# A change to a kernel

A Trainium2 kernel in Tile for eight cores. Each change is traced through the code before it is run; then its result is given, and at the end why.

## The inputs

From the reference program:

~~~python
kernel_name = 'mk_metaformer_d1_conv_nhwc512_r4_25d84a'
~~~

The reference program's inputs, by name, type and shape, before any split over the cores:

~~~text
x: bfloat16 [16, 16, 48, 128]
L0_conv_Wq: bfloat16 [128, 128]
L0_conv_Wk: bfloat16 [128, 128]
L0_conv_Wv: bfloat16 [128, 128]
L0_conv_Wo: bfloat16 [128, 128]
L0_conv_rel_pos_bias: bfloat16 [95, 8]
L0_conv_particle_rel_pos_bias: bfloat16 [31, 8]
L0_ffn_Wg: bfloat16 [128, 8]
L0_ffn_W1: bfloat16 [8, 128, 512]
L0_ffn_b1: bfloat16 [8, 512]
L0_ffn_W2: bfloat16 [8, 512, 128]
L0_ffn_b2: bfloat16 [8, 128]
~~~

## The kernel

This version passes the check below. Parts that the changes do not touch are left out, as marked.

~~~python
import math
import concourse.bass as bass
import concourse.tile as tile
from concourse import mybir
from concourse.masks import make_identity
BF = mybir.dt.bfloat16
F32 = mybir.dt.float32
ALU = mybir.AluOpType
ACTF = mybir.ActivationFunctionType
NB = 2
T, N, C = 48, 16, 128
L = T * N
TL, TG = 6, 8
NI = 12
MASK = -1.0e30
def input_shard_spec():
    return {"x": (("core_a", "core_b", "hbm"), None, None, None)}
def kernel(tc: tile.TileContext, ins: dict, outs: list) -> None:
    nc = tc.nc
    x, out = ins["x"], outs[0]
    Wq, Wk, Wv, Wo = (ins["L0_conv_" + n] for n in ("Wq", "Wk", "Wv", "Wo"))
    rel, prel = ins["L0_conv_rel_pos_bias"], ins["L0_conv_particle_rel_pos_bias"]
    Wg, W1, b1, W2, b2 = (ins["L0_ffn_" + n] for n in ("Wg", "W1", "b1", "W2", "b2"))
    from contextlib import ExitStack
    with ExitStack() as ctx:
        const = ctx.enter_context(tc.sbuf_pool(name="const", bufs=1))
        work = ctx.enter_context(tc.sbuf_pool(name="work", bufs=2))
        ppool = ctx.enter_context(tc.sbuf_pool(name="ppool", bufs=5))
        hpool = ctx.enter_context(tc.sbuf_pool(name="hpool", bufs=3))
        ps_big = ctx.enter_context(tc.psum_pool(name="ps_big", bufs=2))
        ps_acc = ctx.enter_context(tc.psum_pool(name="ps_acc", bufs=1))
        ps_m = ctx.enter_context(tc.psum_pool(name="ps_m", bufs=1))
        m_count = [0]
        ET = mybir.EngineType
        ctx.enter_context(tc.manual_schedule(engines={ET.PE, ET.Activation, ET.DVE, ET.Pool}))
        def m_tile(shape, dtype, name):
            m_count[0] += 1
            return ps_m.tile(shape, dtype, name=name, tag=f"m{m_count[0] % 2}")
        X = const.tile([128, NB, L], BF, name="X")
        def load_x(eng, b):
            eng.dma_start(out=X[:, b, :], in_=x[b].rearrange("n (tg tl) c -> tg n (tl c)", tl=TL))
        wq = const.tile([128, 128], BF, name="wq")
        wk = const.tile([128, 128], BF, name="wk")
        wv = const.tile([128, 128], BF, name="wv")
        Tt = const.tile([128, T, 8], BF, name="Tt")
        Pt = const.tile([128, N, 8], BF, name="Pt")
        ra, pa = rel[:, :], prel[:, :]
        def load_tables(eng, h0):
            eng.dma_start(out=Tt[h0 + 16:h0 + 64].rearrange("p t h -> p (t h)"),
                          in_=bass.AP(ra.tensor, ra.offset, [[8, 48], [1, 384]]))
            eng.dma_start(out=Pt[h0:h0 + 16].rearrange("p t h -> p (t h)"),
                          in_=bass.AP(pa.tensor, pa.offset, [[8, 16], [1, 128]]))
        warm = const.tile([128, 512], BF, name="warm")
# ... lines 54 to 63 left out
        woa = const.tile([128, 2, 128], BF, name="woa")
        wg = const.tile([128, 8], BF, name="wg")
        b2r = const.tile([8, 128], BF, name="b2r")
        w1 = const.tile([128, 8, 512], BF, name="w1")
        w1raw = const.tile([128, 8, 512], BF, name="w1raw")
        w1last = const.tile([128, 8, 512], BF, name="w1last")
        w2 = const.tile([128, 32, 128], BF, name="w2")
        w1f = w1[:].rearrange("p e f -> p (e f)")
        def late_loads():
            for a in range(4):
                nc.sync.dma_start(out=woa[32 * a:32 * a + 16, :, :],
                                  in_=Wo[:, :].rearrange("(g a e) c -> a e g c", g=2, a=4)[a])
            nc.sync.dma_start(out=wg[:], in_=Wg[:, :])
            nc.sync.dma_start(out=b2r[:], in_=b2[:, :])
            wl = W1[:, 127, :]
            nc.sync.dma_start(out=w1last[:], in_=bass.AP(wl.tensor, wl.offset, [[0, 128], [128 * 512, 8], [1, 512]]))
            for e in range(0, 8, 4):
                nc.sync.dma_start(out=w1raw[:, e:e + 4, :], in_=W1[e:e + 4].rearrange("e d f -> d e f"))
            for e in range(0, 8, 4):
                nc.sync.dma_start(out=w2[:, 4 * e:4 * e + 16, :],
                                  in_=W2[e:e + 4].rearrange("e (i p) d -> p (e i) d", p=128))
        eps1 = const.tile([128, 1], F32, name="eps1")
        mhalf = const.tile([128, 6], F32, name="mhalf")
        ebase = const.tile([128, 6], F32, name="ebase")
        Et = const.tile([128, T], BF, name="Et")
        En = const.tile([128, N], BF, name="En")
        maskc = const.tile([128, 4], F32, name="maskc")
        sel4 = const.tile([128, 4], BF, name="sel4")
        onec = const.tile([128, 1], BF, name="onec")
# ... lines 93 to 97 left out
        ident = const.tile([128, 128], BF, name="ident")
        def half_consts(h0):
            hs = slice(h0, h0 + 64)
            nc.gpsimd.affine_select(out=Et[hs], in_=Et[hs], pattern=[[1, T]],
                                    compare_op=ALU.is_equal, fill=0.0, base=-63, channel_multiplier=1)
            nc.gpsimd.affine_select(out=En[hs], in_=En[hs], pattern=[[1, N]],
                                    compare_op=ALU.is_equal, fill=0.0, base=-15, channel_multiplier=1)
        def head_mask(h0):
            m = maskc[h0:h0 + 64]
            nc.gpsimd.affine_select(out=m, in_=m, pattern=[[-16, 4]],
                                    compare_op=ALU.is_ge, fill=0.0, base=0, channel_multiplier=1)
            nc.gpsimd.affine_select(out=m, in_=m, pattern=[[16, 4]],
                                    compare_op=ALU.is_ge, fill=0.0, base=15, channel_multiplier=-1)
        def causal(h0):
            hs = slice(h0, h0 + 64)
            nc.gpsimd.affine_select(out=Tt[hs], in_=Tt[hs], pattern=[[-1, T], [0, 8]],
                                    compare_op=ALU.is_ge, fill=MASK, base=63, channel_multiplier=-1)
        QA = [[const.tile([128, L], BF, name=f"qa{b}{g}") for g in range(2)] for b in range(NB)]
        KB = [[const.tile([128, 4, NI, 64], BF, name=f"kb{b}{g}") for g in range(2)] for b in range(NB)]
        VB = [const.tile([128, NI, 4, 64], BF, name=f"vb{b}") for b in range(NB)]
        qrows = [slice(0, 64), slice(64, 128)]
        brows = [slice(64, 128), slice(0, 64)]
        def onehot_rows(copy, g):
            r = brows[g]
            copy(out=QA[0][g][r].rearrange("p (t n) -> p t n", n=N),
                 in_=Et[r].unsqueeze(2).broadcast_to([64, T, N]))
            r = slice(r.start, r.start + 16)
            copy(out=QA[0][g][r].rearrange("p (t n) -> p t n", n=N),
                 in_=En[r].unsqueeze(1).broadcast_to([16, T, N]))
        def bias_rows(eng, g, i0, ni):
            r = brows[g]
            eng.tensor_tensor(
                out=KB[0][g][r, :, i0:i0 + ni, :].rearrange("p a i (tl n) -> p a (i tl) n", n=N),
                in0=Tt[r, 4 * i0:4 * (i0 + ni), 4 * g:4 * g + 4].rearrange("p t a -> p a t").unsqueeze(3).broadcast_to([64, 4, 4 * ni, N]),
                in1=Pt[r, :, 4 * g:4 * g + 4].rearrange("p n a -> p a n").unsqueeze(2).broadcast_to([64, 4, 4 * ni, N]),
                op=ALU.add)
        def vb_static(b, eng):
            eng.memset(VB[b][:], 0.0)
            for a2 in range(2):
                eng.memset(VB[b][64 * a2:64 * a2 + 64, :, :, 32 * a2 + 16:32 * a2 + 17], 1.0)
        def ln_stats(src, tg):
            st = work.tile([128, TL, 6], F32, name="st", tag="st" + tg)
            mv = work.tile([128, TL, 2], F32, name="mv", tag="mv" + tg)
            for tl in range(TL):
                nc.vector.bn_stats(out=st[:, tl, :], in_=src[:, tl, :])
            for tl in range(TL):
                nc.vector.bn_aggr(out=mv[:, tl, :], in_=st[:, tl, :])
            return mv
        def ln_rstd(mv, eps, tg):
            rs = work.tile([128, TL], F32, name="rs", tag="rs" + tg)
            ve = work.tile([128, TL], F32, name="ve", tag="ve" + tg)
            nc.vector.tensor_scalar(out=ve[:], in0=mv[:, :, 1], scalar1=eps, scalar2=None, op0=ALU.add)
            nc.gpsimd.tensor_tensor(out=rs[:], in0=ve[:], in1=mhalf[:], op=ALU.pow)
            return rs
        def ln_apply(src, dst, mv, rs):
            for tl in range(TL):
                nc.vector.tensor_scalar(out=dst[:, tl, :], in0=src[:, tl, :], scalar1=mv[:, tl, 0:1],
                                        scalar2=rs[:, tl:tl + 1], op0=ALU.subtract, op1=ALU.mult)
        def x_tok(b):
            return X[:, b, :].rearrange("p (tl c) -> p tl c", c=C)
        XT = [const.tile([128, L], BF, name=f"XT{b}") for b in range(NB)]
        kT = [const.tile([128, L], BF, name=f"kT{b}") for b in range(NB)]
        def make_xt(b, xn, after=None):
            pt = m_tile([128, TL, 128], BF, "pt")
            for tl in range(TL):
                nc.tensor.transpose(pt[:, tl, :], xn[:, tl, :], ident[:])
            if after is not None:
                after()
            for h in range(2):
                nc.vector.tensor_copy(
                    XT[b][:].rearrange("c (tg tl n) -> c tl tg n", tl=TL, n=N)[:, :, 4 * h:4 * h + 4],
                    pt[:].rearrange("c tl (tg n) -> c tl tg n", n=N)[:, :, 4 * h:4 * h + 4])
        def proj(b, w, h):
            p = m_tile([128, 384], F32, "pj")
            nc.tensor.matmul(p[:], lhsT=w[:], rhs=XT[b][:, 384 * h:384 * h + 384], start=True, stop=True)
            return p
        def k_out(b, p, h, c0=0, c1=384):
            nc.vector.tensor_copy(kT[b][:, 384 * h + c0:384 * h + c1], p[:, c0:c1])
        def q_out(b, p, h, g, eng):
            r = qrows[g]
            o, i = QA[b][g][r, 384 * h:384 * h + 384], p[r]
            if eng is nc.scalar:
                nc.scalar.mul(out=o, in_=i, mul=0.25)
            else:
                nc.vector.tensor_scalar(out=o, in0=i, scalar1=0.25, scalar2=None, op0=ALU.mult)
        def k_blocks(b, g, i0, ni, engs=None):
            r = qrows[g]
            for ua in range(4):
                eng = engs[ua] if engs else nc.vector
                eng.tensor_scalar(out=KB[b][g][r, ua, i0:i0 + ni, :],
                                  in0=kT[b][r, 64 * i0:64 * (i0 + ni)].rearrange("p (i k) -> p i k", k=64),
                                  scalar1=maskc[r, ua:ua + 1], scalar2=None, op0=ALU.mult)
        def v_proj(b, i0):
            pv = m_tile([128, 6, 4, 16], F32, "pv")
            for i in range(6):
                for a2 in range(2):
                    nc.tensor.matmul(pv[64 * a2:64 * a2 + 64, i], lhsT=XT[b][:, 64 * (i0 + i):64 * (i0 + i) + 64],
                                     rhs=wv[:].rearrange("c (p a e) -> c a p e", a=2, e=16)[:, a2],
                                     start=(i == 0), stop=(i == 5), skip_group_check=True)
            for a2 in range(2):
                r = slice(64 * a2, 64 * a2 + 64)
                nc.vector.tensor_copy(VB[b][r, i0:i0 + 6, :, 32 * a2:32 * a2 + 16], pv[r])
        last_exp = [None]
        NOSYNC = mybir.DependencyInfo(mybir.DependencyClass.NoSync, mybir.DependencyReason.DATA)
# ... lines 202 to 214 left out
        for t0 in range(0, total, 1024):
# ... lines 216 to 227 left out
        def s_step(b, g, tile_):
            t0, w, mine, _ = tile_
            S = ps_big.tile([128, 1024], F32, name="S", tag="big")
            P = ppool.tile([128, 1024], BF, name="P")
            for (p, n, i, u, q) in mine:
                for a2 in range(2):
                    rows = slice(64 * a2, 64 * a2 + 64)
                    nc.tensor.matmul(S[rows, p - t0:p - t0 + n], lhsT=KB[b][g][:, 2 * u + a2, i, :],
                                     rhs=QA[b][g][:, q:q + n], start=True, stop=True)
            last_exp[0] = nc.scalar.activation(out=P[:, :w], in_=S[:, :w], func=ACTF.Exp)
            return P
        def av_step(b, g, tile_, P, accs):
            t0, w, _, av = tile_
            for pc in av:
                p, n, i, u, q = pc
                hi = q >= 512
                q0 = q - 512 * hi
                nc.tensor.matmul(accs[hi][64 * u:64 * u + 64, q0:q0 + n], lhsT=VB[b][:, i, 2 * g + u, :],
                                 rhs=P[:, p - t0:p - t0 + n], start=first_k[(u, hi)] is pc,
                                 stop=last_k[(u, hi)] is pc, skip_group_check=True)
        YS = [[const.tile([128, L], BF, name=f"ys{b}{g}") for g in range(2)] for b in range(NB)]
        def attention_stream(order, stages):
            slots = [(b, g, j) for (b, g) in order for j in range(len(ptiles))]
            accs = {}
            pend = []
            acc1 = ps_acc.tile([128, 512], F32, name="acc1", tag="acc1")
            def flush():
                b, g, j, P = pend.pop(0)
                if j == 0:
                    accs[(b, g)] = [ps_acc.tile([128, 512], F32, name="acc0", tag="acc0"),
                                    acc1[:, 256 * g:256 * g + 256]]
                a = accs[(b, g)]
                av_step(b, g, ptiles[j], P, a)
                if j == lo_end:
                    nc.vector.tensor_copy(YS[b][g][:, 0:512], a[0][:])
                if j == len(ptiles) - 1:
                    nc.vector.tensor_copy(YS[b][g][:, 512:768], a[1])
            for k, (b, g, j) in enumerate(slots):
                P = s_step(b, g, ptiles[j])
                pend.append((b, g, j, P))
                if len(pend) > 2:
                    flush()
                for f in stages.get(k, ()):
                    f()
            while pend:
                flush()
        flag = const.tile([1, 1], mybir.dt.int32, name="flag")
        okc = const.tile([128, NB], F32, name="okc")
        okb = const.tile([128, NB], BF, name="okb")
        SAFE = float(NB * 48 * 128)
        def check(b, lt):
            lf = lt[:].rearrange("p g j a -> p (g j a)")
            ge = work.tile([128, 48], F32, name="ge")
            nc.vector.tensor_scalar(out=ge[:], in0=lf, scalar1=1e-25, scalar2=None, op0=ALU.is_ge)
            ok = work.tile([128, 48], F32, name="ok")
            nc.vector.scalar_tensor_tensor(out=ok[:], in0=lf, scalar=1e30, in1=ge[:],
                                           op0=ALU.is_le, op1=ALU.mult, accum_out=okc[:, b:b + 1])
            nc.vector.tensor_copy(okb[:, b:b + 1], okc[:, b:b + 1])
        def count_bad():
            pc = m_tile([1, 1], F32, "pc")
            for b in range(NB):
                nc.tensor.matmul(pc[:], lhsT=okb[:, b:b + 1], rhs=onec[:], start=(b == 0), stop=(b == NB - 1))
            nc.vector.tensor_scalar(out=flag[:], in0=pc[:], scalar1=-1.0, scalar2=SAFE, op0=ALU.mult, op1=ALU.add)
        selh = const.tile([4, 4, 64], BF, name="selh")
        def make_selh():
            nc.gpsimd.memset(selh[:], 1.0)
            nc.gpsimd.affine_select(out=selh[:], in_=selh[:], pattern=[[-1, 4], [0, 64]], compare_op=ALU.is_equal,
                                    fill=0.0, base=0, channel_multiplier=1)
        def attention_with_max(b):
            for g in range(2):
                mx = const.tile([128, 6, 4], F32, name="mx", tag="mx")
                nc.vector.memset(mx[:], -3.0e38)
                with tc.For_i(0, NI, 1) as i:
                    for j in range(6):
# ... lines 302 to 305 left out
                        m1 = work.tile([128, 4], F32, name="m1")
                        nc.vector.tensor_reduce(out=m1[:], in_=sp[:], axis=mybir.AxisListType.X, op=ALU.max)
                        nc.vector.tensor_tensor(out=mx[:, j, :], in0=mx[:, j, :], in1=m1[:], op=ALU.max)
                nm = work.tile([128, 6, 4], BF, name="nm")
# ... lines 310 to 313 left out
                nmt = const.tile([4, L], BF, name="nmt", tag="nmt")
                nc.vector.tensor_copy(nmt[:], pn[:])
                ya = const.tile([128, L], F32, name="ya", tag="ya")
                nc.vector.memset(ya[:], 0.0)
                with tc.For_i(0, NI, 1) as i:
                    kbi = work.tile([128, 4, 64], BF, name="kbi")
                    nc.vector.tensor_copy(kbi[:], KB[b][g][:, :, bass.ds(i, 1), :].rearrange("p a i k -> p a (i k)"))
                    vbi = work.tile([128, 4, 64], BF, name="vbi")
                    nc.vector.tensor_copy(vbi[:], VB[b][:, bass.ds(i, 1), :, :].rearrange("p i u k -> p (i u) k"))
                    for q0, q1 in ((0, 512), (512, L)):
                        acc = ps_acc.tile([128, 512], F32, name="gacc", tag="acc1")
                        for u in range(2):
                            S = m_tile([128, 512], F32, "fS")
                            P = work.tile([128, 512], BF, name="fP")
                            for a2 in range(2):
                                rows = slice(64 * a2, 64 * a2 + 64)
                                nc.tensor.matmul(S[rows, 0:q1 - q0],
                                                 lhsT=kbi[:, 2 * u + a2, :],
                                                 rhs=QA[b][g][:, q0:q1], start=True, stop=False)
# ... lines 333 to 335 left out
                            nc.tensor.matmul(acc[64 * u:64 * u + 64, 0:q1 - q0],
                                             lhsT=vbi[:, 2 * g + u, :],
                                             rhs=P[:, 0:q1 - q0], start=True, stop=True, skip_group_check=True)
                        nc.vector.tensor_tensor(out=ya[:, q0:q1], in0=ya[:, q0:q1], in1=acc[:, 0:q1 - q0], op=ALU.add)
                nc.vector.tensor_copy(YS[b][g][:], ya[:])
        X1B = const.tile([128, NB, TL, C], F32, name="X1B")
        b2b = const.tile([128, 128], F32, name="b2b")
        two = const.tile([8, 128], BF, name="two")
        def b2_sum():
            pb2 = m_tile([128, 128], F32, "pb2")
            nc.tensor.matmul(pb2[:], lhsT=two[:], rhs=b2r[:], start=True, stop=True)
            nc.vector.tensor_copy(b2b[:], pb2[:])
        def fold_w1(e):
            nc.gpsimd.tensor_tensor(out=w1[:, e, :], in0=w1raw[:, e, :], in1=w1last[:, e, :], op=ALU.subtract)
            if e == 7:
                nc.sync.dma_start(out=w1[127:128], in_=b1[:, :].unsqueeze(0))
        tiles = [(b, tl) for b in range(NB) for tl in range(TL)]
        sizes = [4, 4, 2, 1, 1]
        chunks = [tiles[sum(sizes[:k]):sum(sizes[:k + 1])] for k in range(len(sizes))]
        WT = [const.tile([128, 2, n, 128], BF, name=f"wt{c}") for c, n in enumerate(sizes)]
        def post(b):
            lt = m_tile([128, 2, 6, 4], F32, "lt")
            for g in range(2):
                for j in range(6):
                    nc.tensor.matmul(lt[:, g, j, :], lhsT=YS[b][g][:, 128 * j:128 * j + 128], rhs=sel4[:],
                                     start=(g == 0 and j == 0), stop=(g == 1 and j == 5), skip_group_check=True)
            check(b, lt)
            R = work.tile([128, 2, 6, 4], BF, name="R")
            with nc.allow_low_precision("softmax normalizer in bf16"):
                nc.vector.reciprocal(out=R[:], in_=lt[:])
            RX = work.tile([128, 2, 6, 4, 32], BF, name="RX")
            for g in range(2):
                nc.gpsimd.tensor_copy(RX[:, g], R[:, g].unsqueeze(3).broadcast_to([128, 6, 4, 32]))
            yield 3
            YN = [work.tile([128, L], BF, name=f"yn{g}") for g in range(2)]
            for g in range(2):
                for j0 in (0, 3):
                    rb = m_tile([128, 384], F32, "rb")
                    for j in range(3):
                        nc.tensor.matmul(rb[:, 128 * j:128 * j + 128],
                                         lhsT=RX[:, g, j0 + j].rearrange("p a e -> p (a e)"),
                                         rhs=ident[:], start=(j == 0), stop=(j == 2), skip_group_check=True)
                    cs = slice(128 * j0, 128 * j0 + 384)
                    hv = lambda ap: ap.rearrange("p (tg tl n) -> p tg tl n", tl=TL, n=N)
                    nc.vector.tensor_tensor(
                        out=YN[g][:].rearrange("p (tl tg n) -> p tg tl n", tl=TL, n=N)[:, 4 * (j0 // 3):4 * (j0 // 3) + 4],
                        in0=hv(YS[b][g][:, cs]), in1=hv(rb[:]), op=ALU.mult)
                yield 1
            X1 = work.tile([128, TL, C], F32, name="X1")
            for t0 in (0, 3):
                po = m_tile([128, 3, C], F32, "po")
                for j in range(3):
                    for g in range(2):
                        nc.tensor.matmul(po[:, j, :],
                                         lhsT=YN[g][:, 128 * (t0 + j):128 * (t0 + j) + 128],
                                         rhs=woa[:, g, :], start=(j == 0 and g == 0), stop=(j == 2 and g == 1),
                                         skip_group_check=True)
                nc.vector.tensor_tensor(out=X1[:, t0:t0 + 3, :],
                                        in0=X[:, b, :].rearrange("p (tl c) -> p tl c", c=C)[:, t0:t0 + 3, :],
                                        in1=po[:], op=ALU.add)
            yield 1
            mv = ln_stats(X1, "b")
            rs = ln_rstd(mv, 1e-5, "b")
            nc.gpsimd.tensor_tensor(out=X1B[:, b], in0=X1[:],
                                    in1=b2b[:].unsqueeze(1).broadcast_to([128, TL, C]), op=ALU.add)
            yield 3
            xn2 = work.tile([128, TL, C], BF, name="xn2")
            ln_apply(X1, xn2, mv, rs)
            yield 2
            pt = m_tile([128, TL, 128], BF, "pt2")
            for tl in range(TL):
                nc.tensor.transpose(pt[:, tl, :], xn2[:, tl, :], ident[:])
            XT2 = work.tile([128, TL, 128], BF, name="XT2")
            nc.vector.tensor_copy(XT2[:], pt[:])
            yield 1
            pg = m_tile([128, TL, 8], F32, "pg")
            for tl in range(TL):
                nc.tensor.matmul(pg[:, tl, :], lhsT=XT2[:, tl, :], rhs=wg[:], start=(tl == 0), stop=(tl == 5),
                                 skip_group_check=True)
            m8 = work.tile([128, TL, 8], F32, name="m8")
            for tl in range(TL):
                nc.vector.max(out=m8[:, tl, :], in_=pg[:, tl, :])
            d = work.tile([128, TL], F32, name="d")
            nc.vector.tensor_tensor(out=d[:], in0=m8[:, :, 1], in1=m8[:, :, 0], op=ALU.subtract)
            e = work.tile([128, TL], F32, name="e")
            if b == 0:
# ... lines 422 to 426 left out
            pp = work.tile([128, 2, TL], F32, name="pp")
# ... lines 428 to 430 left out
            wx = work.tile([128, 2, TL, C], BF, name="wx")
            nc.gpsimd.memset(wx[:, :, :, 127:128], 1.0)
            for c, ch in enumerate(chunks):
# ... lines 434 to 438 left out
                for j in range(nj):
                    for k in range(2):
                        nc.vector.tensor_scalar(out=wx[:, k, tl0 + j, 0:127], in0=xn2[:, tl0 + j, 0:127],
                                                scalar1=pp[:, k, tl0 + j:tl0 + j + 1], scalar2=None, op0=ALU.mult)
                yield 1 if nj < 4 else 2
                pw = m_tile([128, 2, nj, 128], BF, "pw")
                for k in range(2):
                    for j in range(nj):
                        nc.tensor.transpose(pw[:, k, j, :], wx[:, k, tl0 + j, :], ident[:])
                nc.vector.tensor_copy(WT[c][:, :, j0:j0 + nj, :], pw[:])
                yield 1
        def stepper(gen):
            wait = [0]
            def step():
                if wait[0] > 0:
                    wait[0] -= 1
                if wait[0] == 0:
                    wait[0] = next(gen, 10 ** 9)
            return step
        def out_chunk(c, acc):
            ch, nt = chunks[c], sizes[c]
            runs = []
            for j, (b, tl) in enumerate(ch):
                if runs and runs[-1][1] == b:
                    runs[-1][3] += 1
                else:
                    runs.append([j, b, tl, 1])
            O = const.tile([128, nt, C], BF, name=f"O{c}")
            for j, b, tl, n in runs:
                nc.vector.tensor_tensor(out=O[:, j:j + n, :], in0=acc[:, j:j + n, :],
                                        in1=X1B[:, b, tl:tl + n, :], op=ALU.add)
            every = const.tile([128, 8, nt, C], BF, name=f"every{c}")
            ev = every[:].rearrange("p r j c -> p r (j c)")
            with tc.collective(replica_groups=[list(range(8))], shared_outs=[every[:]], sems=1) as cc:
                (recv,) = cc.sems
                cc.remote_dma_broadcast_einops(ev, O[:].rearrange("p j c -> p (j c)"), remote_sem=recv, repeat="R p f -> S p R f")
                cc.wait_inc(recv, 16, acquire=[every[:]])
            for j, b, tl, n in runs:
                ov = out[:, :, :, :].rearrange("(r b) n (tg tl) c -> b tg n r tl c", b=2, tl=TL)[b]
                for r in range(8):
                    eng = nc.scalar if c == len(chunks) - 1 and r % 2 else nc.sync
                    eng.dma_start(out=ov[:, :, r, tl:tl + n, :], in_=every[:, r, j:j + n, :])
        K_CHECK = 5
        def ffn_stream(pre_check, at_check, fallback, stages):
            units = []
            for c, nt in enumerate(sizes):
                nh = 4 // nt
                units += [(c, h0, nh) for h0 in range(0, 32, nh)]
            accs = {}
            pend = []
            def front(c, h0, nh, H):
                nt = sizes[c]
                G = ps_big.tile([128, nh, 2, nt * 128], F32, name="G", tag="big")
                wv_ = WT[c][:].rearrange("p k j t -> p (k j t)")
                for h in range(nh):
                    gv = G[:, h].rearrange("p k t -> p (k t)")
                    for q in range(0, 256 * nt, 512):
                        q1 = min(q + 512, 256 * nt)
                        nc.tensor.matmul(gv[:, q:q1], lhsT=w1f[:, 128 * (h0 + h):128 * (h0 + h) + 128],
                                         rhs=wv_[:, q:q1], start=True, stop=True, skip_group_check=True)
                return nc.scalar.activation(out=H[:], in_=G[:], func=ACTF.Gelu)
            def back(c, h0, nh, H):
                nt = sizes[c]
                acc = accs[c]
                HS = hpool.tile([128, nh, nt * 128], BF, name="HS", tag="HS")
                nc.vector.tensor_tensor(out=HS[:], in0=H[:, :, 0, :], in1=H[:, :, 1, :], op=ALU.add)
                for h in range(nh):
                    for j in range(nt):
                        ht = h0 + h
                        nc.tensor.matmul(acc[:, j, :], lhsT=HS[:, h, 128 * j:128 * j + 128], rhs=w2[:, ht, :],
                                         start=(ht == 0 and j == 0), stop=(ht == 31 and j == nt - 1), skip_group_check=True)
            def new_h(c, nh):
                return hpool.tile([128, nh, 2, sizes[c] * 128], BF, name="H", tag="H")
            def flush():
                c, h0, nh, H = pend.pop(0)
                if h0 == 0:
                    accs[c] = ps_acc.tile([128, sizes[c], 128], F32, name="facc", tag=f"acc{c % 2}")
                back(c, h0, nh, H)
                if h0 + nh == 32:
                    out_chunk(c, accs[c])
            for k, (c, h0, nh) in enumerate(units):
                H = new_h(c, nh)
                gi = front(c, h0, nh, H)
                if k == 0:
                    tc.add_manual_dep(gi.ins, last_exp[0].ins.name, NOSYNC, reason="one table switch")
                pend.append((c, h0, nh, H))
                if len(pend) > 2:
                    flush()
                if k < len(pre_check):
                    pre_check[k]()
                if k == K_CHECK:
                    def redo():
                        n_back = k + 1 - len(pend)
                        for c2, h2, nh2 in units[:n_back]:
                            H2 = new_h(c2, nh2)
                            front(c2, h2, nh2, H2)
                            back(c2, h2, nh2, H2)
                        for p_ in pend:
                            front(*p_)
                    fallback(redo)
                elif k > K_CHECK:
                    stages()
            while pend:
                flush()
        junk = work.tile([128, 2], F32, name="junk")
        nc.scalar.activation(out=junk[:, 0:1], in_=eps1[:], func=ACTF.Sqrt)
        nc.gpsimd.memset(ident[:], 1.0)
        nc.gpsimd.affine_select(out=ident[:], in_=ident[:], pattern=[[-1, 128]], compare_op=ALU.is_equal,
# ... lines 547 to 550 left out
        causal(64)
        bias_rows(nc.gpsimd, 0, 2, 2)
        head_mask(64)
        causal(0)
        pwm = m_tile([128, 512], F32, "warmup")
        for k in range(12):
            nc.tensor.matmul(pwm[:], lhsT=warm[:, 0:128], rhs=warm[:], start=(k == 0), stop=(k == 11))
        vb_static(0, nc.vector)
        onehot_rows(nc.scalar.copy, 0)
        onehot_rows(nc.scalar.copy, 1)
        mv0 = ln_stats(x_tok(0), "a")
        sd0 = work.tile([128, TL], F32, name="sd0")
        nc.scalar.activation(out=sd0[:], in_=mv0[:, :, 1], func=ACTF.Sqrt, bias=eps1[:, 0:1])
        nc.scalar.activation(out=junk[:, 1:2], in_=eps1[:], func=ACTF.Exp)
        bias_rows(nc.vector, 0, 0, 2)
        rs0 = work.tile([128, TL], F32, name="rs0")
        nc.vector.reciprocal(out=rs0[:], in_=sd0[:])
        xn0 = work.tile([128, TL, C], BF, name="xn", tag="xn")
        ln_apply(x_tok(0), xn0, mv0, rs0)
        make_xt(0, xn0)
        pk = proj(0, wk, 0)
        pq0 = proj(0, wq, 0)
        k_out(0, pk, 0, 0, 128)
        q_out(0, pq0, 0, 0, nc.scalar)
        k_blocks(0, 0, 0, 2, (nc.vector, nc.vector, nc.gpsimd, nc.gpsimd))
        k_out(0, pk, 0, 128, 384)
        pq1 = proj(0, wq, 1)
        q_out(0, pq1, 1, 0, nc.scalar)
        bias_rows(nc.gpsimd, 0, 4, 3)
        bias_rows(nc.gpsimd, 0, 7, 3)
        bias_rows(nc.gpsimd, 0, 10, 2)
        for i0 in (0, 3, 6, 9):
            bias_rows(nc.gpsimd, 1, i0, 3)
        nc.gpsimd.memset(woa[:], 0.0)
        late_loads()
        for g in range(2):
            nc.sync.dma_start(out=QA[1][g][brows[g]], in_=QA[0][g][brows[g]])
            nc.sync.dma_start(out=KB[1][g][brows[g]], in_=KB[0][g][brows[g]])
        vb_static(1, nc.gpsimd)
        nc.gpsimd.affine_select(out=sel4[:], in_=sel4[:], pattern=[[-32, 4]],
                                compare_op=ALU.is_equal, fill=0.0, base=-16, channel_multiplier=1)
        nc.gpsimd.memset(two[:], 2.0)
        make_selh()
        st = {}
        def b1_xn():
            xn = work.tile([128, TL, C], BF, name="xn", tag="xn")
            ln_apply(x_tok(1), xn, st["mv"], st["rs"])
            st["xn"] = xn
        def b1_stats():
            mv = ln_stats(x_tok(1), "a")
            st.update(mv=mv, rs=ln_rstd(mv, 1e-6, "a"))
        def b1_q(h):
            p = proj(1, wq, h)
            for g in range(2):
                q_out(1, p, h, g, nc.vector)
        step0 = stepper(post(0))
        slots = {
            0: [lambda: k_blocks(0, 0, 2, 4), lambda: q_out(0, pq0, 0, 1, nc.vector), lambda: q_out(0, pq1, 1, 1, nc.vector)],
            1: [lambda: v_proj(0, 0)],
            2: [lambda: k_out(0, proj(0, wk, 1), 1), lambda: k_blocks(0, 0, 6, 6)],
            3: [lambda: v_proj(0, 6)],
            5: [lambda: k_blocks(0, 1, 0, 12)],
            6: [b1_stats],
            10: [b1_xn],
            13: [lambda: make_xt(1, st["xn"])],
            14: [lambda: k_out(1, proj(1, wk, 0), 0), lambda: k_out(1, proj(1, wk, 1), 1)],
            15: [lambda: b1_q(0)],
            16: [lambda: b1_q(1), lambda: k_blocks(1, 0, 0, 12)],
            18: [lambda: v_proj(1, 0)],
            19: [lambda: v_proj(1, 6)],
            21: [lambda: k_blocks(1, 1, 0, 12), b2_sum],
        }
        for e in range(8):
            slots.setdefault(8 + e, []).append(lambda e=e: fold_w1(e))
        for k in range(23, 40):
            slots.setdefault(k, []).append(step0)
        attention_stream([(0, 0), (0, 1), (1, 0), (1, 1)], slots)
        for _ in range(12):
            step0()
        def fallback(redo):
            bad = nc.values_load(flag[0:1, 0:1], min_val=0, max_val=int(SAFE))
            with tc.If(bad > 0, preferred_fallthrough_block=False):
                for b in range(NB):
                    attention_with_max(b)
                for _ in post(0):
                    pass
                redo()
        def check1():
            lt = m_tile([128, 2, 6, 4], F32, "lt")
            for g in range(2):
                for j in range(6):
                    nc.tensor.matmul(lt[:, g, j, :], lhsT=YS[1][g][:, 128 * j:128 * j + 128], rhs=sel4[:],
                                     start=(g == 0 and j == 0), stop=(g == 1 and j == 5), skip_group_check=True)
            check(1, lt)
        ffn_stream([lambda: None, check1, lambda: None, count_bad], None, fallback, stepper(post(1)))
~~~

## The check

Each version is built for the chip and then run in the instruction-level simulator with its race detector on. The run must end, and the outputs must be finite and agree with the reference within bounds. A version can fail by a data race, a semaphore race, a deadlock, NaN or inf, wrong values, a read of memory that it has not written, or a refusal by the build. The simulator fills memory that was never written with NaN and refuses most reads of bytes that still belong to an earlier tile. Tile gives a tile its slot at its first write; tiles of one tag take their slots in the order in which the code first writes them, while other ready work may be reordered; a deadlock over slots is found when the kernel is built. The race detector takes semaphore waits and drains, with what follows from them, as order. Queue order serves between TensorE's matmuls and transposes, except in the row-tile case below; on another engine it does not order a compute instruction's write after an earlier compute instruction's read, whatever the distance. It also counts as data races, when nothing orders them, two engines on one PSUM bank and 32-partition quadrant, reads included; two matmuls from different row tiles of one tiling mode into one bank and quadrant; and two Pool instructions in which different Q7 cores both read or both write the same 16 partitions, the cores being counted from each operand's start partition. A wait on an engine's compute instruction covers its earlier compute instructions. Most reads of SBUF or PSUM bytes last written under another tensor's name are refused, padding included.

## Change 1, to the kernel above

~~~diff
--- before.py
+++ after.py
@@ -26,19 +26,29 @@
         const = ctx.enter_context(tc.sbuf_pool(name="const", bufs=1))
         work = ctx.enter_context(tc.sbuf_pool(name="work", bufs=2))
         ppool = ctx.enter_context(tc.sbuf_pool(name="ppool", bufs=5))
-        hpool = ctx.enter_context(tc.sbuf_pool(name="hpool", bufs=3))
+        hpool = ctx.enter_context(tc.sbuf_pool(name="hpool", bufs=5))
         ps_big = ctx.enter_context(tc.psum_pool(name="ps_big", bufs=2))
         ps_acc = ctx.enter_context(tc.psum_pool(name="ps_acc", bufs=1))
         ps_m = ctx.enter_context(tc.psum_pool(name="ps_m", bufs=1))
         m_count = [0]
+        m_tags = [["m0", "m1"]]
+        def m_tile(shape, dtype, name):
+            m_count[0] += 1
+            return ps_m.tile(shape, dtype, name=name, tag=m_tags[0][m_count[0] % len(m_tags[0])])
+        halves = [True]
+        def mm(out, lhsT, rhs, start=True, stop=True):
+            for c0 in ((0, 64) if halves[0] else (0,)):
+                c = slice(c0, c0 + 64) if halves[0] else slice(0, 128)
+                nc.tensor.matmul(out[c], lhsT=lhsT[:, c], rhs=rhs, start=start, stop=stop, skip_group_check=True)
+        def tp(out, in_):
+            for c0 in ((0, 64) if halves[0] else (0,)):
+                c = slice(c0, c0 + 64) if halves[0] else slice(0, 128)
+                nc.tensor.transpose(out[c], in_[:, c], ident[:])
         ET = mybir.EngineType
         ctx.enter_context(tc.manual_schedule(engines={ET.PE, ET.Activation, ET.DVE, ET.Pool}))
-        def m_tile(shape, dtype, name):
-            m_count[0] += 1
-            return ps_m.tile(shape, dtype, name=name, tag=f"m{m_count[0] % 2}")
         X = const.tile([128, NB, L], BF, name="X")
         def load_x(eng, b):
-            eng.dma_start(out=X[:, b, :], in_=x[b].rearrange("n (tg tl) c -> tg n (tl c)", tl=TL))
+            eng.dma_start(out=X[:, b, :], in_=x[b].rearrange("n (tg tl) c -> (n tg) (tl c)", tl=TL))
         wq = const.tile([128, 128], BF, name="wq")
         wk = const.tile([128, 128], BF, name="wk")
         wv = const.tile([128, 128], BF, name="wv")
@@ -160,16 +170,16 @@
         def make_xt(b, xn, after=None):
             pt = m_tile([128, TL, 128], BF, "pt")
             for tl in range(TL):
-                nc.tensor.transpose(pt[:, tl, :], xn[:, tl, :], ident[:])
+                tp(pt[:, tl, :], xn[:, tl, :])
             if after is not None:
                 after()
             for h in range(2):
                 nc.vector.tensor_copy(
                     XT[b][:].rearrange("c (tg tl n) -> c tl tg n", tl=TL, n=N)[:, :, 4 * h:4 * h + 4],
-                    pt[:].rearrange("c tl (tg n) -> c tl tg n", n=N)[:, :, 4 * h:4 * h + 4])
-        def proj(b, w, h):
-            p = m_tile([128, 384], F32, "pj")
-            nc.tensor.matmul(p[:], lhsT=w[:], rhs=XT[b][:, 384 * h:384 * h + 384], start=True, stop=True)
+                    pt[:].rearrange("c tl (n tg) -> c tl tg n", n=N)[:, :, 4 * h:4 * h + 4])
+        def proj(b, w, h, out=None):
+            p = m_tile([128, 384], F32, "pj") if out is None else out
+            mm(p, w, XT[b][:, 384 * h:384 * h + 384])
             return p
         def k_out(b, p, h, c0=0, c1=384):
             nc.vector.tensor_copy(kT[b][:, 384 * h + c0:384 * h + c1], p[:, c0:c1])
@@ -250,16 +260,15 @@
             slots = [(b, g, j) for (b, g) in order for j in range(len(ptiles))]
             accs = {}
             pend = []
-            acc1 = ps_acc.tile([128, 512], F32, name="acc1", tag="acc1")
+            acc = ps_acc.tile([128, 1024], F32, name="acc", tag="acc")
             def flush():
                 b, g, j, P = pend.pop(0)
                 if j == 0:
-                    accs[(b, g)] = [ps_acc.tile([128, 512], F32, name="acc0", tag="acc0"),
-                                    acc1[:, 256 * g:256 * g + 256]]
+                    accs[(b, g)] = [acc[:, 0:512], acc[:, 512 + 256 * g:768 + 256 * g]]
                 a = accs[(b, g)]
                 av_step(b, g, ptiles[j], P, a)
                 if j == lo_end:
-                    nc.vector.tensor_copy(YS[b][g][:, 0:512], a[0][:])
+                    nc.vector.tensor_copy(YS[b][g][:, 0:512], a[0])
                 if j == len(ptiles) - 1:
                     nc.vector.tensor_copy(YS[b][g][:, 512:768], a[1])
             for k, (b, g, j) in enumerate(slots):
@@ -321,7 +330,7 @@
                     vbi = work.tile([128, 4, 64], BF, name="vbi")
                     nc.vector.tensor_copy(vbi[:], VB[b][:, bass.ds(i, 1), :, :].rearrange("p i u k -> p (i u) k"))
                     for q0, q1 in ((0, 512), (512, L)):
-                        acc = ps_acc.tile([128, 512], F32, name="gacc", tag="acc1")
+                        acc = ps_acc.tile([128, 512], F32, name="gacc", tag="acc")
                         for u in range(2):
                             S = m_tile([128, 512], F32, "fS")
                             P = work.tile([128, 512], BF, name="fP")
@@ -343,7 +352,7 @@
         two = const.tile([8, 128], BF, name="two")
         def b2_sum():
             pb2 = m_tile([128, 128], F32, "pb2")
-            nc.tensor.matmul(pb2[:], lhsT=two[:], rhs=b2r[:], start=True, stop=True)
+            mm(pb2, two, b2r[:])
             nc.vector.tensor_copy(b2b[:], pb2[:])
         def fold_w1(e):
             nc.gpsimd.tensor_tensor(out=w1[:, e, :], in0=w1raw[:, e, :], in1=w1last[:, e, :], op=ALU.subtract)
@@ -357,8 +366,7 @@
             lt = m_tile([128, 2, 6, 4], F32, "lt")
             for g in range(2):
                 for j in range(6):
-                    nc.tensor.matmul(lt[:, g, j, :], lhsT=YS[b][g][:, 128 * j:128 * j + 128], rhs=sel4[:],
-                                     start=(g == 0 and j == 0), stop=(g == 1 and j == 5), skip_group_check=True)
+                    mm(lt[:, g, j, :], YS[b][g][:, 128 * j:128 * j + 128], sel4[:])
             check(b, lt)
             R = work.tile([128, 2, 6, 4], BF, name="R")
             with nc.allow_low_precision("softmax normalizer in bf16"):
@@ -372,13 +380,11 @@
                 for j0 in (0, 3):
                     rb = m_tile([128, 384], F32, "rb")
                     for j in range(3):
-                        nc.tensor.matmul(rb[:, 128 * j:128 * j + 128],
-                                         lhsT=RX[:, g, j0 + j].rearrange("p a e -> p (a e)"),
-                                         rhs=ident[:], start=(j == 0), stop=(j == 2), skip_group_check=True)
+                        mm(rb[:, 128 * j:128 * j + 128], RX[:, g, j0 + j].rearrange("p a e -> p (a e)"), ident[:])
                     cs = slice(128 * j0, 128 * j0 + 384)
                     hv = lambda ap: ap.rearrange("p (tg tl n) -> p tg tl n", tl=TL, n=N)
                     nc.vector.tensor_tensor(
-                        out=YN[g][:].rearrange("p (tl tg n) -> p tg tl n", tl=TL, n=N)[:, 4 * (j0 // 3):4 * (j0 // 3) + 4],
+                        out=YN[g][:].rearrange("p (tl n tg) -> p tg tl n", tl=TL, n=N)[:, 4 * (j0 // 3):4 * (j0 // 3) + 4],
                         in0=hv(YS[b][g][:, cs]), in1=hv(rb[:]), op=ALU.mult)
                 yield 1
             X1 = work.tile([128, TL, C], F32, name="X1")
@@ -386,10 +392,8 @@
                 po = m_tile([128, 3, C], F32, "po")
                 for j in range(3):
                     for g in range(2):
-                        nc.tensor.matmul(po[:, j, :],
-                                         lhsT=YN[g][:, 128 * (t0 + j):128 * (t0 + j) + 128],
-                                         rhs=woa[:, g, :], start=(j == 0 and g == 0), stop=(j == 2 and g == 1),
-                                         skip_group_check=True)
+                        mm(po[:, j, :], YN[g][:, 128 * (t0 + j):128 * (t0 + j) + 128], woa[:, g, :],
+                           start=g == 0, stop=g == 1)
                 nc.vector.tensor_tensor(out=X1[:, t0:t0 + 3, :],
                                         in0=X[:, b, :].rearrange("p (tl c) -> p tl c", c=C)[:, t0:t0 + 3, :],
                                         in1=po[:], op=ALU.add)
@@ -404,14 +408,13 @@
             yield 2
             pt = m_tile([128, TL, 128], BF, "pt2")
             for tl in range(TL):
-                nc.tensor.transpose(pt[:, tl, :], xn2[:, tl, :], ident[:])
+                tp(pt[:, tl, :], xn2[:, tl, :])
             XT2 = work.tile([128, TL, 128], BF, name="XT2")
             nc.vector.tensor_copy(XT2[:], pt[:])
             yield 1
             pg = m_tile([128, TL, 8], F32, "pg")
             for tl in range(TL):
-                nc.tensor.matmul(pg[:, tl, :], lhsT=XT2[:, tl, :], rhs=wg[:], start=(tl == 0), stop=(tl == 5),
-                                 skip_group_check=True)
+                mm(pg[:, tl, :], XT2[:, tl, :], wg[:])
             m8 = work.tile([128, TL, 8], F32, name="m8")
             for tl in range(TL):
                 nc.vector.max(out=m8[:, tl, :], in_=pg[:, tl, :])
@@ -444,7 +447,7 @@
                 pw = m_tile([128, 2, nj, 128], BF, "pw")
                 for k in range(2):
                     for j in range(nj):
-                        nc.tensor.transpose(pw[:, k, j, :], wx[:, k, tl0 + j, :], ident[:])
+                        tp(pw[:, k, j, :], wx[:, k, tl0 + j, :])
                 nc.vector.tensor_copy(WT[c][:, :, j0:j0 + nj, :], pw[:])
                 yield 1
         def stepper(gen):
@@ -474,10 +477,9 @@
                 cc.remote_dma_broadcast_einops(ev, O[:].rearrange("p j c -> p (j c)"), remote_sem=recv, repeat="R p f -> S p R f")
                 cc.wait_inc(recv, 16, acquire=[every[:]])
             for j, b, tl, n in runs:
-                ov = out[:, :, :, :].rearrange("(r b) n (tg tl) c -> b tg n r tl c", b=2, tl=TL)[b]
-                for r in range(8):
-                    eng = nc.scalar if c == len(chunks) - 1 and r % 2 else nc.sync
-                    eng.dma_start(out=ov[:, :, r, tl:tl + n, :], in_=every[:, r, j:j + n, :])
+                ov = out[:, :, :, :].rearrange("(r b) n (tg tl) c -> b (n tg) r tl c", b=2, tl=TL)[b]
+                nc.sync.dma_start(out=ov[:, :, tl:tl + n, :].rearrange("p r tl c -> p r (tl c)"),
+                                  in_=every[:, :, j:j + n, :].rearrange("p r j c -> p r (j c)"))
         K_CHECK = 5
         def ffn_stream(pre_check, at_check, fallback, stages):
             units = []
@@ -486,9 +488,10 @@
                 units += [(c, h0, nh) for h0 in range(0, 32, nh)]
             accs = {}
             pend = []
-            def front(c, h0, nh, H):
+            def front(k, c, h0, nh, H):
                 nt = sizes[c]
-                G = ps_big.tile([128, nh, 2, nt * 128], F32, name="G", tag="big")
+                pool, tag = (ps_acc, "acc") if k % 3 == 2 else (ps_big, "big")
+                G = pool.tile([128, nh, 2, nt * 128], F32, name="G", tag=tag)
                 wv_ = WT[c][:].rearrange("p k j t -> p (k j t)")
                 for h in range(nh):
                     gv = G[:, h].rearrange("p k t -> p (k t)")
@@ -497,7 +500,7 @@
                         nc.tensor.matmul(gv[:, q:q1], lhsT=w1f[:, 128 * (h0 + h):128 * (h0 + h) + 128],
                                          rhs=wv_[:, q:q1], start=True, stop=True, skip_group_check=True)
                 return nc.scalar.activation(out=H[:], in_=G[:], func=ACTF.Gelu)
-            def back(c, h0, nh, H):
+            def back(k, c, h0, nh, H):
                 nt = sizes[c]
                 acc = accs[c]
                 HS = hpool.tile([128, nh, nt * 128], BF, name="HS", tag="HS")
@@ -510,19 +513,19 @@
             def new_h(c, nh):
                 return hpool.tile([128, nh, 2, sizes[c] * 128], BF, name="H", tag="H")
             def flush():
-                c, h0, nh, H = pend.pop(0)
+                k, c, h0, nh, H = pend.pop(0)
                 if h0 == 0:
-                    accs[c] = ps_acc.tile([128, sizes[c], 128], F32, name="facc", tag=f"acc{c % 2}")
-                back(c, h0, nh, H)
+                    accs[c] = ps_m.tile([128, sizes[c], 128], F32, name="facc", tag="m1" if c in (0, 1, 3) else "m0")
+                back(k, c, h0, nh, H)
                 if h0 + nh == 32:
                     out_chunk(c, accs[c])
             for k, (c, h0, nh) in enumerate(units):
                 H = new_h(c, nh)
-                gi = front(c, h0, nh, H)
+                gi = front(k, c, h0, nh, H)
                 if k == 0:
                     tc.add_manual_dep(gi.ins, last_exp[0].ins.name, NOSYNC, reason="one table switch")
-                pend.append((c, h0, nh, H))
-                if len(pend) > 2:
+                pend.append((k, c, h0, nh, H))
+                if len(pend) > 3:
                     flush()
                 if k < len(pre_check):
                     pre_check[k]()
@@ -531,10 +534,10 @@
                         n_back = k + 1 - len(pend)
                         for c2, h2, nh2 in units[:n_back]:
                             H2 = new_h(c2, nh2)
-                            front(c2, h2, nh2, H2)
-                            back(c2, h2, nh2, H2)
+                            front(0, c2, h2, nh2, H2)
+                            back(0, c2, h2, nh2, H2)
                         for p_ in pend:
-                            front(*p_)
+                            front(0, *p_[1:])
                     fallback(redo)
                 elif k > K_CHECK:
                     stages()
@@ -552,9 +555,11 @@
         bias_rows(nc.gpsimd, 0, 2, 2)
         head_mask(64)
         causal(0)
-        pwm = m_tile([128, 512], F32, "warmup")
-        for k in range(12):
-            nc.tensor.matmul(pwm[:], lhsT=warm[:, 0:128], rhs=warm[:], start=(k == 0), stop=(k == 11))
+        fill_ps = ps_acc.tile([128, 512], F32, name="fill", tag="acc")
+        def warm_up(k, n=512):
+            for _ in range(k):
+                nc.tensor.matmul(fill_ps[:, 0:n], lhsT=warm[:, 0:128], rhs=warm[:, 0:n], start=True, stop=True)
+        warm_up(12)
         vb_static(0, nc.vector)
         onehot_rows(nc.scalar.copy, 0)
         onehot_rows(nc.scalar.copy, 1)
@@ -565,28 +570,40 @@
         bias_rows(nc.vector, 0, 0, 2)
         rs0 = work.tile([128, TL], F32, name="rs0")
         nc.vector.reciprocal(out=rs0[:], in_=sd0[:])
+        nm0 = work.tile([128, TL], F32, name="nm0")
+        nc.vector.scalar_tensor_tensor(out=nm0[:], in0=mv0[:, :, 0], scalar=-1.0, in1=rs0[:], op0=ALU.mult, op1=ALU.mult)
         xn0 = work.tile([128, TL, C], BF, name="xn", tag="xn")
-        ln_apply(x_tok(0), xn0, mv0, rs0)
-        make_xt(0, xn0)
-        pk = proj(0, wk, 0)
-        pq0 = proj(0, wq, 0)
-        k_out(0, pk, 0, 0, 128)
+        for tl in range(TL):
+            if tl % 2:
+                nc.scalar.activation(out=xn0[:, tl, :], in_=x_tok(0)[:, tl, :], func=ACTF.Identity,
+                                     scale=rs0[:, tl:tl + 1], bias=nm0[:, tl:tl + 1])
+            else:
+                nc.vector.tensor_scalar(out=xn0[:, tl, :], in0=x_tok(0)[:, tl, :], scalar1=mv0[:, tl, 0:1],
+                                        scalar2=rs0[:, tl:tl + 1], op0=ALU.subtract, op1=ALU.mult)
+        make_xt(0, xn0, after=lambda: warm_up(2, 256))
+        pq = ps_big.tile([128, 2, 512], F32, name="pq", tag="big")
+        pq0, pq1 = pq[:, 0, 0:384], pq[:, 1, 0:384]
+        pk0 = proj(0, wk, 0)
+        proj(0, wq, 0, out=pq0)
+        proj(0, wq, 1, out=pq1)
+        pk1 = proj(0, wk, 1)
+        warm_up(4)
+        k_out(0, pk0, 0, 0, 128)
         q_out(0, pq0, 0, 0, nc.scalar)
-        k_blocks(0, 0, 0, 2, (nc.vector, nc.vector, nc.gpsimd, nc.gpsimd))
-        k_out(0, pk, 0, 128, 384)
-        pq1 = proj(0, wq, 1)
         q_out(0, pq1, 1, 0, nc.scalar)
+        k_blocks(0, 0, 0, 2)
+        k_out(0, pk0, 0, 128, 384)
         bias_rows(nc.gpsimd, 0, 4, 3)
         bias_rows(nc.gpsimd, 0, 7, 3)
         bias_rows(nc.gpsimd, 0, 10, 2)
-        for i0 in (0, 3, 6, 9):
+        for i0 in (6, 9):
             bias_rows(nc.gpsimd, 1, i0, 3)
         nc.gpsimd.memset(woa[:], 0.0)
         late_loads()
-        for g in range(2):
-            nc.sync.dma_start(out=QA[1][g][brows[g]], in_=QA[0][g][brows[g]])
-            nc.sync.dma_start(out=KB[1][g][brows[g]], in_=KB[0][g][brows[g]])
-        vb_static(1, nc.gpsimd)
+        def static_b1():
+            for g in range(2):
+                nc.sync.dma_start(out=QA[1][g][brows[g]], in_=QA[0][g][brows[g]])
+                nc.sync.dma_start(out=KB[1][g][brows[g]], in_=KB[0][g][brows[g]])
         nc.gpsimd.affine_select(out=sel4[:], in_=sel4[:], pattern=[[-32, 4]],
                                 compare_op=ALU.is_equal, fill=0.0, base=-16, channel_multiplier=1)
         nc.gpsimd.memset(two[:], 2.0)
@@ -607,10 +624,12 @@
         slots = {
             0: [lambda: k_blocks(0, 0, 2, 4), lambda: q_out(0, pq0, 0, 1, nc.vector), lambda: q_out(0, pq1, 1, 1, nc.vector)],
             1: [lambda: v_proj(0, 0)],
-            2: [lambda: k_out(0, proj(0, wk, 1), 1), lambda: k_blocks(0, 0, 6, 6)],
+            2: [lambda: k_out(0, pk1, 1), lambda: k_blocks(0, 0, 6, 6)],
             3: [lambda: v_proj(0, 6)],
+            4: [lambda: bias_rows(nc.vector, 1, 0, 3), lambda: bias_rows(nc.vector, 1, 3, 3)],
             5: [lambda: k_blocks(0, 1, 0, 12)],
-            6: [b1_stats],
+            6: [static_b1, b1_stats],
+            7: [lambda: vb_static(1, nc.gpsimd)],
             10: [b1_xn],
             13: [lambda: make_xt(1, st["xn"])],
             14: [lambda: k_out(1, proj(1, wk, 0), 0), lambda: k_out(1, proj(1, wk, 1), 1)],
@@ -627,6 +646,8 @@
         attention_stream([(0, 0), (0, 1), (1, 0), (1, 1)], slots)
         for _ in range(12):
             step0()
+        halves[0] = False
+        m_tags[0] = ["m0"]
         def fallback(redo):
             bad = nc.values_load(flag[0:1, 0:1], min_val=0, max_val=int(SAFE))
             with tc.If(bad > 0, preferred_fallthrough_block=False):
~~~

### Trace

**Step 1. The diff in order.**
- `hpool` goes from 3 to 5 buffers.
- `m_tile` moves and takes its tags from `m_tags`; new `mm` and `tp` split output partitions into 0:64 and 64:128 while `halves[0]`.
- `load_x`, `make_xt`, the `YN` view and the output view change the token partition order from (tg n) to (n tg).
- `proj` gains `out`.
- `acc0`/`acc1` become one [128,1024] tile under tag "acc"; `gacc` uses that tag.
- `post` and `b2_sum` use `mm`/`tp` with other start flags.
- The output goes out as one DMA per run instead of eight.
- `front` takes `k` and puts G on "acc" for `k % 3 == 2`; `facc` moves to `ps_m`; `pend` is one deeper.
- The warm-up uses tile `fill` on "acc"; `nm0` and ScalarE Identity share the first norm.
- `pq` sits on "big"; `pk1` is computed early.
- Bias rows for g=1, `static_b1` and `vb_static(1, ...)` move into the slots.
- After attention `halves[0] = False` and `m_tags[0] = ["m0"]`.

**Step 2. Space.** PSUM: "big" is 2 x 4096 B (4 banks), "acc" 4096 B (2 banks), m0 and m1 one bank each: 8 banks. `G` is `nh*2*nt*128*4` = 4096 B in every chunk, and `facc` at most 2048 B.
SBUF, bytes per partition, small tiles rounded to 32: const comes to 141344, of which KB 24576, VB 12288, `every` 24576 and the four w1/w2 tiles 32768. `work` comes to 2 x 20544 = 41088, `ppool` 10240, `hpool` 5 x 3072 = 15360. The sum is 208032. The Trainium skill's SBUF page leaves 224 - 16 = about 208 KiB, so about 4,800 remain. Left-out lines could add small tiles; nothing printed suggests kilobytes.

**Step 3. Does the new token order agree everywhere?** In x, stride n is 48*128 = 6144 and stride tg is 768; 8*768 = 6144, so (n tg) merges. `pt` columns are then n*8+tg, read as `"c tl (n tg) -> c tl tg n"`; `XT` stays (tg tl n). `YN` is written through `(tl n tg)`, so `po` rows are n*8+tg, as X's rows are. The output view uses `(n tg)`, and `r (tl c)` matches `every`'s `r (j c)`. All four uses agree.

**Step 4. Halved matmuls.** `mm` writes `out[c]` from `lhsT[:, c]`: 64 output partitions starting at 0 or 64, with all contraction rows. These are column tiles of one row tile, so the row-tile conflict does not arise. `tp` has `in_[:, c]` [128,64] giving [64,128], consistent with out = in.T @ identity on the TensorE page.
Does `start=True` on every `lt`, `rb` and `pg` matmul lose data? The PSUM page says that first_mm clears bits of the bank and quadrants, not data; each of those is a complete product. In `po`, `start=g == 0, stop=g == 1` opens j's group on each half, and g=1 adds to it before j+1 opens. No open group is cleared.

**Step 5. "m" tags at the start.** Counts: `pt` 1 (m1), `pk0` 2 (m0), `pk1` 3 (m1), `v_proj(0,0)` 4 (m0), `v_proj(0,6)` 5 (m1). `pk0`'s last read, `k_out(0, pk0, 0, 128, 384)`, is before slot 1. `pk1` is read in slot 2, before slot 3 wants m1. No wait runs backwards.

**Step 6. "big" with `pq`.** `pq` takes one slot and S of k=0 the other. S of k=1 needs `pq` or S of k=0 released; `pq`'s last readers are the two `q_out(..., 1, nc.vector)` in slot 0, emitted before `s_step` of k=1 and independent of it. S of k=0 reads `QA[0][0]`, whose q rows ScalarE has written for both halves. Closed.

**Step 7. "acc" through its tenants.** `fill` is written by 12, 2 and 4 matmuls and read by nothing; all precede the first `av_step`. The single `acc` then serves four (b,g) passes. Low columns lie in its first bank, high ones in the second. `YS` copies are emitted at `lo_end` and at the last tile, before the next pass writes those columns; Tile serialises the same-bank pairs. The g=1 high group opens after g=0's closed. Then G of k=2 follows the last `YS` copy.

**Step 8. FFN slots.** Units: 32, 32, 16, 8, 8. `pend` flushes from k=3. G of k waits for the Gelu of k-3 at most, already emitted. `facc` 0 is first written on m1 at k=3, when attention's m1 tiles are read out and `m_tile` gives only m0. `facc` 1 is written at k=35, after `out_chunk(0)` at k=34.
Could `post(1)` want m0 while `facc` 2 holds it? Its steps fall at k=6 (lt), 9, 10 (rb), 11 (po), 12, 15, 17 (pt2), 18 (pg), then pw at 20, 23, 26, 29 if left-out lines keep only b=1's chunks. `facc` 2 starts at k=67. At 29 against 67 the margin is wide. Chunk 1 fronts start at k=32, after its pw at 20. Chunks 3 and 4 alternate m1 and m0 behind `out_chunk(1)` and `out_chunk(2)`.

**Step 9. Fallback at k=5.** `pend` holds units 3, 4, 5, so `n_back` = 3. `facc` 0 is live on m1, and the branch's printed `m_tile` calls take m0, one live at a time: S is read into P before the next S, and rb, po, pw are each evacuated first. `gacc` takes "acc" after unit 5's Gelu. `redo` uses `front(0, ...)`, hence "big". Five H slots hold three pending and one new. `attention_with_max` is partly left out, so its unseen m tiles cannot be judged.

**Step 10. First norm.** `nm0` = (mean * -1) * rs0, so ScalarE gives x*rs0 - mean*rs0, VectorE's formula. Scale and bias are [128,1] columns written before. Odd and even tl are disjoint. The activation page lists identity among the cheap functions in every set.

**Step 11. Moved static work.** KB[0][1] bias rows: i 0..5 on VectorE in slot 4, 6..11 on Pool before the stream. The first readers are `static_b1` in slot 6 and `s_step(0, 1, ...)` in slot 10. Tt[0:64] and Pt[0:64] start in one quadrant, so the two-input hang does not arise. KB[1] and QA[1] are used from slot 20. `vb_static(1, nc.gpsimd)` in slot 7 precedes `v_proj(1, 0)` in slot 18, and its overlapping memsets are true write-after-write pairs that Tile tracks. With `k_blocks(0, 0, 0, 2)` on VectorE, a Pool neighbour goes away.

**Step 12. Weighing.** No printed line leads to a failure. Remaining exposures are the SBUF total, about 4,800 B under the limit, and unseen lines of the fallback on one m slot. The riskiest new access is `facc` on `ps_m` beside `post(1)`'s tiles; `m_tags[0] = ["m0"]` closes it, with `post(1)` over long before `facc` 2. The forecast is a pass.

Verdict before the run: it passes the check (chance of passing: 83 in 100).

### Result

The version passed the check.

## Why change 1 passed

A near version read memory that it had not written, or went out of bounds:

~~~text
concourse.bass_interp.WorkerFailure: Worker process crashed during simulation: 1 (exit code 1), 2 (exit code 1), 3 (exit code 1), 4 (exit code 1), 5 (exit code 1), 6 (exit code 1), 7 (exit code 1), 8 (exit code 1)
Worker 1 raised RuntimeError: Attempt to read data for sbuf tensor kb01_165 (id: 34) accessed memory that's partially uninitialized
(The other workers' errors are in this exception's `raised`, and on stderr.)
~~~

From that version to this one:

~~~diff
--- before.py
+++ after.py
@@ -601,7 +601,8 @@
         nc.gpsimd.memset(woa[:], 0.0)
         late_loads()
-        for g in range(2):
-            nc.sync.dma_start(out=QA[1][g][brows[g]], in_=QA[0][g][brows[g]])
-            nc.sync.dma_start(out=KB[1][g][brows[g]], in_=KB[0][g][brows[g]])
+        def static_b1():
+            for g in range(2):
+                nc.sync.dma_start(out=QA[1][g][brows[g]], in_=QA[0][g][brows[g]])
+                nc.sync.dma_start(out=KB[1][g][brows[g]], in_=KB[0][g][brows[g]])
         nc.gpsimd.affine_select(out=sel4[:], in_=sel4[:], pattern=[[-32, 4]],
                                 compare_op=ALU.is_equal, fill=0.0, base=-16, channel_multiplier=1)
@@ -628,5 +629,5 @@
             4: [lambda: bias_rows(nc.vector, 1, 0, 3), lambda: bias_rows(nc.vector, 1, 3, 3)],
             5: [lambda: k_blocks(0, 1, 0, 12)],
-            6: [b1_stats],
+            6: [static_b1, b1_stats],
             7: [lambda: vb_static(1, nc.gpsimd)],
             10: [b1_xn],
~~~

The easiest break is the copy of batch 0's static rows into batch 1. Change 1 leaves only `for i0 in (6, 9)` on Pool before the stream. The other six of twelve blocks of `KB[0][1]`, rows 0:64, are first written in slot 4 by `bias_rows(nc.vector, 1, 0, 3)` and `bias_rows(nc.vector, 1, 3, 3)`. `static_b1` is called in slot 6, so its DMA `out=KB[1][g][brows[g]], in_=KB[0][g][brows[g]]` is traced after all four writers and Tile makes it wait for them.

The near version issued the same DMAs right after `late_loads()`, before the stream. Dependencies follow the order in which the code writes accesses, so a later VectorE write cannot be a producer for that read. The message names `kb01_165`, that is `KB[0][1]`, as "partially uninitialized": blocks 6 to 11 written, 0 to 5 not. The reader is the g=1 `KB` copy: the message does not name the instruction, but the two differing hunks move only these DMAs, and no other of them reads `KB[0][1]`. The kernel before change 1 was protected by `for i0 in (0, 3, 6, 9)` on Pool ahead of them.

The deciding rule, no read before the first write in code order, comes from the code, the check's description and the message.

On a chip. No chip run of this version is shown, and a pass in the simulator leaves that open.

The trace in hindsight. The forecast was right. Step 11 decided it: it placed the slot 4 writes before `static_b1` in slot 6. Step 12 ranked `facc` as riskiest, while the near run failed on `KB[0][1]`.

Step 8 is false in "then pw at 20, 23, 26, 29", "At 29 against 67" and "after its pw at 20": from k=18 the printed `yield 1 if nj < 4 else 2` and `yield 1`, with nj of 2, 2, 1, 1, give 19, 21, 23, 25. Left-out yields could shift these; the margin to 67 stays wide. Step 1's "with other start flags" does not hold for `b2_sum`, whose matmul keeps `start=True, stop=True` through the defaults of `mm`.

The SBUF sum, 208032 B with about 4,800 left, recounts correctly over printed tiles; the passing build settles the space and slot doubts. Step 9 rested partly on left-out lines, and the result does not show whether the fallback branch was taken.

To carry over. When part of a buffer's initialisation moves into later stream slots, list every reader of the whole buffer, DMA copies to a sibling included, and check that each is emitted after the last moved write of the bytes it reads.
